# A change to a kernel

A Trainium2 kernel in Tile for eight cores. Each change is traced through the code before it is run; then its result is given, and at the end why.

## The inputs

From the reference program:

~~~python
kernel_name = 'mk_decoder_postln_d1_seqx_r4_5ae26f'
~~~

The reference program's inputs, by name, type and shape, before any split over the cores:

~~~text
x: bfloat16 [16, 112, 256]
ctx_768: bfloat16 [16, 375, 192]
L0_attn_Wq: bfloat16 [256, 256]
L0_attn_Wk: bfloat16 [256, 64]
L0_attn_Wv: bfloat16 [256, 64]
L0_attn_Wo: bfloat16 [256, 256]
L0_xattn_Wq: bfloat16 [256, 1024]
L0_xattn_Wk: bfloat16 [192, 1024]
L0_xattn_Wv: bfloat16 [192, 1024]
L0_xattn_Wout: bfloat16 [1024, 256]
L0_xattn_bout: bfloat16 [256]
L0_ffn_W1: bfloat16 [1024, 256]
L0_ffn_b1: bfloat16 [1024]
L0_ffn_W2: bfloat16 [256, 1024]
L0_ffn_b2: bfloat16 [256]
~~~

## The kernel

This version passes the check below.

~~~python
import concourse.bass as bass
from concourse import mybir
FP = mybir.dt.float32
BF = mybir.dt.bfloat16
AF = mybir.ActivationFunctionType
ALU = mybir.AluOpType
ENG = mybir.EngineType
ALL8 = ("core_a", "core_b", "hbm")
NKEY = 6000
NKT = 47
XSCALE = 1.5 / (128 ** 0.5)
CHUNKS = [3, 3, 3, 3, 2]
QT0 = [0, 3, 6, 9, 12]
UNITS = [([0, 1], 96, 0), ([2, 3], 96, 96), ([4], 32, 192)]
def input_shard_spec():
    return {
        "x": (ALL8, None, None),
        "ctx_768": (ALL8, None, None),
        "L0_xattn_Wq": (None, ALL8),
        "L0_xattn_Wk": (None, ALL8),
        "L0_xattn_Wv": (None, ALL8),
    }
def kernel(tc, ins, outs):
    nc = tc.nc
    with (
        tc.sbuf_pool(name="const", bufs=1) as cp,
        tc.sbuf_pool(name="pp", bufs=3) as pp,
        tc.sbuf_pool(name="small", bufs=2) as sm,
        tc.psum_pool(name="ps", bufs=3) as ps,
        tc.psum_pool(name="om", bufs=1) as pom,
    ):
        def const(name, shape, dt=BF):
            return cp.tile(shape, dt, name=name)
        CA = const("CA", [128, 2, 8, 375])
        CB = const("CB", [128, 8, 375])
        XG = [const(f"XG{b}", [128, 8, 2, 112]) for b in range(2)]
        OG = [const(f"OG{u}", [128, 8, t]) for u, (_, t, _) in enumerate(UNITS)]
        FG = [const(f"FG{u}", [t, 8, 256]) for u, (_, t, _) in enumerate(UNITS)]
        shared = [CA, CB, *XG, *OG, *FG]
        with tc.collective(
            replica_groups=[list(range(8))], shared_outs=[t[:] for t in shared], sems=14
        ) as cc:
            sems = list(cc.sems)
            def gather(dst, src):
                s = sems.pop(0)
                inc = cc.remote_dma_broadcast_einops(dst, src, remote_sem=s, repeat="R p f -> S p R f")
                cc.wait_inc(s, inc, acquire=[dst])
            def a2a(dst, src):
                s = sems.pop(0)
                inc = cc.remote_dma_broadcast_einops(dst, src, remote_sem=s, rearrange="R p (S f) -> S p R f")
                cc.wait_inc(s, inc, acquire=[dst])
            with tc.manual_schedule(engines={ENG.PE, ENG.DVE, ENG.Activation, ENG.Pool}):
                _body(tc, nc, ins, outs[0], const, pp, sm, ps, pom, CA, CB, XG, OG, FG, gather, a2a)
def _body(tc, nc, ins, out, const, pp, sm, ps, pom, CA, CB, XG, OG, FG, gather, a2a):
    mm = nc.tensor.matmul
    cl = const("cl", [125, 6, 192])
    ctx_v = ins["ctx_768"].rearrange("b s c -> (b s) c").rearrange("(p i) c -> p i c", i=6)
    nc.scalar.dma_start(out=cl[:], in_=ctx_v)
    xs = const("xs", [112, 2, 256])
    nc.sync.dma_start(out=xs[:], in_=ins["x"].rearrange("b t e -> t b e"))
    wq = const("wq", [128, 2, 256])
    nc.sync.dma_start(out=wq[:], in_=ins["L0_attn_Wq"].rearrange("(k p) n -> p k n", p=128))
    wk = const("wk", [128, 2, 64])
    nc.sync.dma_start(out=wk[:], in_=ins["L0_attn_Wk"].rearrange("(k p) n -> p k n", p=128))
    wv = const("wv", [128, 2, 64])
    nc.sync.dma_start(out=wv[:], in_=ins["L0_attn_Wv"].rearrange("(k p) n -> p k n", p=128))
    ident = const("ident", [128, 128])
    nc.gpsimd.memset(ident[:], 0.0)
    nc.gpsimd.affine_select(
        out=ident[:], in_=ident[:], compare_op=ALU.not_equal, fill=1.0, base=0,
        pattern=[[-1, 128]], channel_multiplier=1,
    )
    wkx = const("wkx", [128, 3, 128])
    wvx = const("wvx", [128, 4, 128])
    for t, n in ((wkx, "L0_xattn_Wk"), (wvx, "L0_xattn_Wv")):
        nc.gpsimd.memset(t[64:128, 1, :], 0.0)
        nc.gpsimd.memset(t[0:64, 2, :], 0.0)
        nc.sync.dma_start(out=t[:, 0, :], in_=ins[n][0:128, :])
        nc.sync.dma_start(out=t[0:64, 1, :], in_=ins[n][128:192, :])
        nc.sync.dma_start(out=t[64:128, 2, :], in_=ins[n][128:192, :])
    nc.gpsimd.tensor_copy(wvx[0:64, 3, :], wvx[0:64, 1, :])
    nc.gpsimd.tensor_copy(wvx[64:128, 3, :], wvx[64:128, 2, :])
    wo = const("wo", [128, 2, 256])
    nc.sync.dma_start(out=wo[:], in_=ins["L0_attn_Wo"].rearrange("(k p) n -> p k n", p=128))
    wqx = const("wqx", [128, 2, 128])
    nc.sync.dma_start(out=wqx[:], in_=ins["L0_xattn_Wq"].rearrange("(k p) n -> p k n", p=128))
    w1 = const("w1", [128, 8, 256])
    nc.sync.dma_start(out=w1[:], in_=ins["L0_ffn_W1"].rearrange("(k p) n -> p k n", p=128))
    w2 = const("w2", [128, 2, 1024])
    nc.sync.dma_start(out=w2[:], in_=ins["L0_ffn_W2"].rearrange("(k p) n -> p k n", p=128))
    wout = const("wout", [128, 8, 256])
    nc.sync.dma_start(out=wout[:], in_=ins["L0_xattn_Wout"].rearrange("(h p) n -> p h n", p=128))
    warm = const("warm", [1, 2], FP)
    nc.vector.memset(warm[:], 0.0)
    nc.scalar.activation(warm[:], warm[:], AF.Exp)
    wkp = const("wkp", [128, 2, 4, 32])
    nc.vector.memset(wkp[:], 0.0)
    wqp = const("wqp", [128, 2, 4, 4, 32])
    nc.vector.memset(wqp[:], 0.0)
    CBf = CB[:].rearrange("p r k -> p (r k)")
    CAf = CA[:].rearrange("p x r k -> p (x r k)")
    neghalf = const("neghalf", [128, 1], FP)
    nc.gpsimd.memset(neghalf[:], -0.5)
    va = const("va", [112, 2, 4, 17])
    nc.gpsimd.memset(va[:, :, :, 16:17], 1.0)
    V = const("V", [128, NKT, 129])
    nc.gpsimd.memset(V[:, :, 128:129], 1.0)
    ones_sq = const("ones_sq", [128, 128], FP)
    nc.gpsimd.memset(ones_sq[:], 1.0)
    b1p = const("b1p", [128, 128])
    b2p = const("b2p", [128, 256])
    bop = const("bop", [128, 256])
    for t in (b1p, b2p, bop):
        nc.gpsimd.memset(t[:], 0.0)
    nc.sync.dma_start(out=b1p[0:8, :], in_=ins["L0_ffn_b1"].rearrange("(f p) -> f p", p=128))
    nc.sync.dma_start(out=b2p[0:1, :], in_=ins["L0_ffn_b2"][:].unsqueeze(0))
    nc.sync.dma_start(out=bop[0:1, :], in_=ins["L0_xattn_bout"][:].unsqueeze(0))
    sel = const("sel", [128, 8, 96])
    e0 = const("e0", [128, 96])
    OM = [pom.tile([128, 512], FP, name=f"om{i}") for i in range(2)]
    mcur = [OM[1], OM[0]]
    def mbank(dt=FP):
        return mcur[0][:] if dt == FP else mcur[0][:].bitcast(dt)
    def obank(dt=FP):
        return mcur[1][:] if dt == FP else mcur[1][:].bitcast(dt)
    def ln_a(src, t):
        st = sm.tile([128, 6], FP, name="st")
        nc.vector.bn_stats(st[:t], src)
        mv = sm.tile([128, 2], FP, name="mv")
        nc.vector.bn_aggr(mv[:t], st[:t])
        ve = sm.tile([128, 1], FP, name="ve")
        nc.vector.tensor_scalar(ve[:t], mv[:t, 1:2], 1e-5, None, op0=ALU.add)
        rs = sm.tile([128, 1], FP, name="rs")
        nc.gpsimd.tensor_tensor(rs[:t], ve[:t], neghalf[:t], op=ALU.pow)
        return mv, rs
    def ln_b(src, t, dst, mvrs):
        mv, rs = mvrs
        nc.vector.tensor_scalar(dst, src, mv[:t, 0:1], rs[:t], op0=ALU.subtract, op1=ALU.mult)
    def ln(src, t, dst):
        ln_b(src, t, dst, ln_a(src, t))
    la = [const(f"la{p}", [128, 3, 125]) for p in range(2)]
    lb = const("lb", [128, 3, 125])
    clf = cl[:].rearrange("p i c -> p (i c)")
    for p in range(2):
        ct = ps.tile([128, 2, 1024], BF, name="s")
        for i in range(3):
            nc.tensor.transpose(ct[:, 0, i * 126 : i * 126 + 125], cl[:, 3 * p + i, 0:128], ident[:125, :125])
        for i in range(3):
            c0 = (3 * p + i) * 192 + (128 if p == 0 else 64)
            nc.tensor.transpose(ct[:, 1, i * 126 : i * 126 + 125], clf[:, c0 : c0 + 128], ident[:125, :125])
        r = slice(64 * p, 64 * p + 64)
        nc.vector.tensor_copy(la[p][:], ct[:, 0, 0:378].rearrange("p (i k) -> p i k", k=126)[:, :, 0:125])
        nc.scalar.copy(lb[r], ct[r, 1, 0:378].rearrange("p (i k) -> p i k", k=126)[:, :, 0:125])
        gather(CA[:, p], la[p][:].rearrange("p i k -> p (i k)"))
    gather(CB[:], lb[:].rearrange("p i k -> p (i k)"))
    for e in range(2):
        nc.vector.tensor_copy(wqp[:, e, :, :, 0:16], wq[:, e, :].rearrange("p (g j d) -> p j g d", g=4, j=4))
    nc.vector.tensor_copy(wkp[:, :, :, 0:16], wk[:].rearrange("p e (g d) -> p e g d", g=4))
    xT = const("xT", [128, 2, 224])
    xt = mbank(BF)[:, 0:448].rearrange("p (e t) -> p e t", e=2)
    for b in range(2):
        for e in range(2):
            nc.tensor.transpose(xt[:, e, b * 112 : b * 112 + 112], xs[:, b, e * 128 : e * 128 + 128], ident[:112, :112])
    nc.vector.tensor_copy(xT[:], xt)
    kv = obank()
    for e in range(2):
        mm(kv[:, 0:224], lhsT=wkp[:, e].rearrange("p g d -> p (g d)"), rhs=xT[:, e, :], start=e == 0, stop=e == 1)
    qs = ps.tile([128, 2, 512], FP, name="s")
    for j in range(4):
        for e in range(2):
            mm(qs[:, j // 2, (j % 2) * 224 : (j % 2) * 224 + 224],
               lhsT=wqp[:, e, j].rearrange("p g d -> p (g d)"), rhs=xT[:, e, :], start=e == 0, stop=e == 1)
    for b in range(2):
        for e in range(2):
            mm(kv[:112, 224 + 64 * b : 288 + 64 * b], lhsT=xT[:, e, b * 112 : b * 112 + 112], rhs=wv[:, e, :],
               start=e == 0, stop=e == 1)
    kT = const("kT", [128, 224])
    nc.scalar.copy(kT[:], kv[:, 0:224])
    qT = const("qT", [128, 4, 224])
    nc.vector.tensor_copy(qT[:, 0:2, :], qs[:, 0, 0:448].rearrange("p (j t) -> p j t", j=2))
    nc.scalar.copy(qT[:, 2:4, :], qs[:, 1, 0:448].rearrange("p (j t) -> p j t", j=2))
    nc.vector.tensor_copy(va[:, :, :, 0:16], kv[:112, 224:352].rearrange("p (b g d) -> p b g d", b=2, g=4))
    x1T = const("x1T", [128, 2, 2, 112])
    PT = []
    def self_s(b):
        P = pp.tile([112, 4, 4, 112], BF, name="PT")
        for gp in range(2):
            s = ps.tile([112, 2, 512], FP, name="s")
            for gi in range(2):
                g = 2 * gp + gi
                mm(s[:, gi, 0:448], lhsT=kT[32 * g : 32 * g + 16, b * 112 : b * 112 + 112],
                   rhs=qT[32 * g : 32 * g + 16, :, b * 112 : b * 112 + 112], start=True, stop=True)
            nc.scalar.activation(P[:, 2 * gp : 2 * gp + 2], s[:, :, 0:448].rearrange("p g (j t) -> p g j t", j=4),
                                 AF.Exp, scale=0.25)
        PT.append(P)
    AVT = []
    def self_av(b):
        if not AVT:
            AVT.append(ps.tile([112, 2, 512], FP, name="s"))
        o = AVT[0][:, b, 0:272].rearrange("p (h d) -> p h d", h=16)
        for h in range(16):
            mm(o[:, h, :], lhsT=PT[b][:, h // 4, h % 4, :], rhs=va[:, b, h // 4, :], start=True, stop=True)
        rec = sm.tile([112, 16], FP, name="rec")
        nc.vector.reciprocal(rec[:], o[:, :, 16])
        on = sm.tile([112, 16, 16], BF, name="on")
        nc.vector.tensor_tensor(on[:], o[:, :, 0:16], rec[:].unsqueeze(2).to_broadcast([112, 16, 16]), op=ALU.mult)
        return on
    def self_o(b, on):
        ot = mbank(BF)[:, 0:224].rearrange("p (e t) -> p e t", e=2)
        for e in range(2):
            nc.tensor.transpose(ot[:, e, :], on[:].rearrange("p h d -> p (h d)")[:, e * 128 : e * 128 + 128], ident[:112, :112])
        oT = sm.tile([128, 2, 112], BF, name="oT")
        nc.vector.tensor_copy(oT[:], ot)
        return oT
    def self_y(b, oT):
        y = obank()[:112, 256 * b : 256 * b + 256]
        for e in range(2):
            mm(y[:, e * 128 : e * 128 + 128], lhsT=xT[:, e, b * 112 : b * 112 + 112], rhs=ident[:], start=e == 0,
               stop=False, skip_group_check=True)
        for e in range(2):
            mm(y, lhsT=oT[:, e, :], rhs=wo[:, e, :], start=False, stop=e == 1, skip_group_check=True)
        return y
    def self_n(y, st):
        x1 = sm.tile([112, 256], BF, name="x1")
        ln_b(y, 112, x1[:], st)
        return x1
    def self_t(b, x1):
        t = mbank(BF)[:, 0:224].rearrange("p (e t) -> p e t", e=2)
        for e in range(2):
            nc.tensor.transpose(t[:, e, :], x1[:, e * 128 : e * 128 + 128], ident[:112, :112])
        nc.vector.tensor_copy(x1T[:, b], t)
        gather(XG[b][:].rearrange("p R e t -> p R (e t)"), x1T[:, b].rearrange("p e t -> p (e t)"))
    w1T = const("w1T", [128, 2, 1024])
    w2T = const("w2T", [128, 8, 256])
    KT = const("KT", [128, NKEY])
    ev = [0]
    def evac(dst, src):
        ev[0] += 1
        if ev[0] > 5 and ev[0] % 2:
            nc.vector.tensor_copy(dst, src)
        else:
            nc.scalar.copy(dst, src)
    def k_proj(g):
        s = ps.tile([128, 2, 512], FP, name="s")
        for i in range(2):
            c0 = (2 * g + i) * 500
            h = c0 // 3000
            mm(s[:, i, 0:500], lhsT=wkx[:, 0, :], rhs=CAf[:, c0 : c0 + 500], start=True, stop=False)
            mm(s[:, i, 0:500], lhsT=wkx[:, 1 + h, :], rhs=CBf[:, c0 - 3000 * h : c0 - 3000 * h + 500], start=False, stop=True)
        evac(KT[:, g * 1000 : g * 1000 + 1000].rearrange("p (i k) -> p i k", i=2), s[:, :, 0:500])
    def v_proj(g):
        s = ps.tile([128, 2, 4, 128], FP, name="s")
        kts = list(range(8 * g, min(8 * g + 8, NKT)))
        for i, kt in enumerate(kts):
            c0 = kt * 128
            n = min(128, NKEY - c0)
            d = s[:, i // 4, i % 4, :]
            mm(d[:n], lhsT=CAf[:, c0 : c0 + n], rhs=wvx[:, 0, :], start=True, stop=False)
            if c0 < 3000 < c0 + n:
                z = const("cbmix", [128, n])
                nc.gpsimd.memset(z[:], 0.0)
                nc.gpsimd.tensor_copy(z[0:64, 0 : 3000 - c0], CBf[0:64, c0:3000])
                nc.gpsimd.tensor_copy(z[64:128, 3000 - c0 : n], CBf[64:128, 0 : c0 + n - 3000])
                mm(d[:n], lhsT=z[:], rhs=wvx[:, 3, :], start=False, stop=True)
            else:
                h = c0 // 3000
                mm(d[:n], lhsT=CBf[:, c0 - 3000 * h : c0 - 3000 * h + n], rhs=wvx[:, 1 + h, :], start=False, stop=True)
        nf = len([kt for kt in kts if kt < NKT - 1])
        src = s[:].rearrange("p a b d -> p (a b) d")
        evac(V[:, 8 * g : 8 * g + nf, 0:128], src[:, 0:nf, :])
        if nf < len(kts):
            nc.vector.tensor_copy(V[:112, NKT - 1, 0:128], src[:112, nf, :])
    self_s(0)
    self_s(1)
    on0 = self_av(0)
    k_proj(0)
    oT0 = self_o(0, on0)
    on1 = self_av(1)
    y0 = self_y(0, oT0)
    st0 = ln_a(y0, 112)
    k_proj(1)
    oT1 = self_o(1, on1)
    v_proj(0)
    y1 = self_y(1, oT1)
    x10 = self_n(y0, st0)
    st1 = ln_a(y1, 112)
    v_proj(1)
    self_t(0, x10)
    x11 = self_n(y1, st1)
    k_proj(2)
    self_t(1, x11)
    v_proj(2)
    QT = const("QT", [128, 14, 8, 16])
    def q_proj(b, rg, tile):
        for e in range(2):
            mm(tile, lhsT=wqx[:, e, :], rhs=XG[b][:, rg * 4 : rg * 4 + 4, e, :], start=e == 0, stop=e == 1)
        src = tile.rearrange("p (r j t) -> p r j t", r=4, j=7)
        for r in range(4):
            nc.vector.tensor_copy(QT[:, b * 7 : b * 7 + 7, rg * 4 + r, :], src[:, r])
    for g in range(3, 6):
        k_proj(g)
        v_proj(g)
        if g == 3:
            s = ps.tile([128, 2, 512], FP, name="s")
            for rg in range(2):
                q_proj(0, rg, s[:, rg, 0:448])
    wabs = const("wabs", [128, 2], FP)
    def w_thr(i):
        w = (w1, w2)[i][:].rearrange("p a b -> p (a b)")
        nc.vector.tensor_reduce(wabs[:, i : i + 1], w, axis=mybir.AxisListType.X, op=ALU.add, apply_absolute_value=True)
    def w_consts():
        nc.vector.tensor_copy(sel[:], ident[:, 0:8].unsqueeze(2).to_broadcast([128, 8, 96]))
        nc.vector.tensor_copy(e0[:], ident[:, 0:1].to_broadcast([128, 96]))
    wt = [const(f"wt{i}", [128, 2048]) for i in range(2)]
    w1t = wt[0][:].rearrange("p (k f) -> p k f", k=2)
    w2t = wt[1][:].rearrange("p (f d) -> p f d", f=8)
    def w_tern():
        tot = mbank()[:, 0:2]
        mm(tot, lhsT=ones_sq[:], rhs=wabs[:], start=True, stop=True)
        thr = const("thr", [128, 2], FP)
        nc.vector.tensor_scalar(thr[:], tot, 1.0 / 262144.0, 1e-8, op0=ALU.mult, op1=ALU.max)
        tp = const("tp", [128, 2], FP)
        nc.vector.tensor_scalar(tp[:], thr[:], 0.5, None, op0=ALU.mult)
        tn = const("tn", [128, 2], FP)
        nc.vector.tensor_scalar(tn[:], thr[:], -0.5, None, op0=ALU.mult)
        for i, w in enumerate((w1T, w2T)):
            wf = w[:].rearrange("p a b -> p (a b)")
            a = const(f"wa{i}", [128, 2048])
            nc.vector.tensor_scalar(a[:], wf, tp[:, i : i + 1], -1.0, op0=ALU.is_gt, op1=ALU.add)
            nc.vector.scalar_tensor_tensor(wt[i][:], wf, tn[:, i : i + 1], a[:], op0=ALU.is_ge, op1=ALU.add)
    X1U, X2, X2T, HT, PRE = {}, {}, {}, {}, {}
    def u_gather(u):
        chs, t, t0 = UNITS[u]
        lh = const(f"x1u{u}", [128, 2, t])
        o = 0
        a = t0
        while a < t0 + t:
            b = a // 112
            z = min(t0 + t, (b + 1) * 112)
            nc.gpsimd.tensor_copy(lh[:, :, o : o + z - a], x1T[:, b, :, a - b * 112 : z - b * 112])
            o += z - a
            a = z
        X1U[u] = lh
    def wout_pre(u, m):
        chs, t, t0 = UNITS[u]
        mm(m[:t], lhsT=e0[:, :t], rhs=bop[:], start=True, stop=False, skip_group_check=True)
        for e in range(2):
            mm(m[:t, e * 128 : e * 128 + 128], lhsT=X1U[u][:, e, :], rhs=ident[:], start=False, stop=False,
               skip_group_check=True)
    def wout_main(u, m):
        chs, t, t0 = UNITS[u]
        for h in range(8):
            mm(m[:t], lhsT=OG[u][:, h, :], rhs=wout[:, h, :], start=False, stop=h == 7, skip_group_check=True)
        x2 = sm.tile([128, 256], BF, name="x2")
        ln(m[:t], t, x2[:t])
        X2[u] = x2
    def u_wout(u):
        m = mbank()[:, 0:256]
        wout_pre(u, m)
        wout_main(u, m)
    def u_x2t(u):
        chs, t, t0 = UNITS[u]
        mt = mbank(BF)[:, 0:256].rearrange("p (e t) -> p e t", e=2)
        for e in range(2):
            nc.tensor.transpose(mt[:, e, :t], X2[u][:t, e * 128 : e * 128 + 128], ident[:t, :t])
        X2T[u] = const(f"x2T{u}", [128, 2, t])
        nc.vector.tensor_copy(X2T[u][:], mt[:, :, :t])
    def ffn1_pre(u, f0, nf, hp):
        t = UNITS[u][1]
        mm(hp, lhsT=b1p[:], rhs=sel[:, f0 : f0 + nf, 0:t], start=True, stop=False, skip_group_check=True)
    def ffn1_main(u, f0, nf, hp):
        t = UNITS[u][1]
        for i in range(nf):
            f = f0 + i
            for e in range(2):
                mm(hp[:, i * t : i * t + t], lhsT=w1t[:, e, f * 128 : f * 128 + 128], rhs=X2T[u][:, e, :], start=False,
                   stop=i == nf - 1 and e == 1, skip_group_check=True)
    def u_ffn1(u, f0, nf):
        t = UNITS[u][1]
        if u not in PRE:
            PRE[u] = const(f"pre{u}", [128, 8, t], FP)
        hp = mbank()[:, 0 : nf * t]
        ffn1_pre(u, f0, nf, hp)
        ffn1_main(u, f0, nf, hp)
        nc.vector.tensor_copy(PRE[u][:, f0 : f0 + nf, :], hp.rearrange("p (f t) -> p f t", f=nf))
    def ffn2_pre(u, m):
        t = UNITS[u][1]
        mm(m[:t], lhsT=e0[:, :t], rhs=b2p[:], start=True, stop=False, skip_group_check=True)
        for e in range(2):
            mm(m[:t, e * 128 : e * 128 + 128], lhsT=X2T[u][:, e, :], rhs=ident[:], start=False, stop=False,
               skip_group_check=True)
    def ffn2_main(u, m):
        chs, t, t0 = UNITS[u]
        for f in range(8):
            mm(m[:t], lhsT=HT[u][:, f, :], rhs=w2t[:, f, :], start=False, stop=f == 7, skip_group_check=True)
        y = const(f"y3{u}", [t, 256])
        ln(m[:t], t, y[:])
        gather(FG[u][:], y[:])
        nc.sync.dma_start(out=out.rearrange("(R b) t e -> (b t) R e", b=2)[t0 : t0 + t], in_=FG[u][:])
    steps = []
    for c, n in enumerate(CHUNKS):
        for k in range(0, NKT, 2):
            steps.append((c, list(range(k, min(k + 2, NKT)))))
    Pt = {}
    ON = {}
    def do_s(i):
        c, kts = steps[i]
        w = CHUNKS[c] * 128
        s = ps.tile([128, 2, 512], FP, name="s")
        kn = 128
        for j, kt in enumerate(kts):
            kn = min(128, NKEY - kt * 128)
            mm(s[:kn, j, 0:w], lhsT=KT[:, kt * 128 : kt * 128 + kn],
               rhs=QT[:, QT0[c] : QT0[c] + CHUNKS[c]].rearrange("p j r t -> p (j r t)"), start=True, stop=True)
        p = pp.tile([128, 2, 384], BF, name="p")
        nc.scalar.activation(p[:kn, 0 : len(kts), 0:w], s[:kn, 0 : len(kts), 0:w], AF.Exp, scale=XSCALE)
        Pt[i] = p
    def do_av(i):
        c, kts = steps[i]
        n = CHUNKS[c]
        if kts[0] == 0:
            mcur[0], mcur[1] = OM[(c + 1) % 2], OM[c % 2]
        o = obank()[:, 0:387].rearrange("p (q d) -> p q d", q=3)
        p = Pt.pop(i)
        for j, kt in enumerate(kts):
            kn = min(128, NKEY - kt * 128)
            for q in range(n):
                mm(o[:, q, :], lhsT=p[:kn, j, q * 128 : q * 128 + 128], rhs=V[:kn, kt, :],
                   start=kt == 0 and q == 0, stop=kt == NKT - 1 and q == n - 1, skip_group_check=True)
        if kts[-1] == NKT - 1:
            rec = sm.tile([128, 3], FP, name="recx")
            nc.vector.reciprocal(rec[:, 0:n], o[:, 0:n, 128])
            on = sm.tile([128, 3, 128], BF, name="onx")
            nc.vector.tensor_tensor(on[:, 0:n], o[:, 0:n, 0:128], rec[:, 0:n].unsqueeze(2).to_broadcast([128, n, 128]),
                                    op=ALU.mult)
            ON[c] = on
    def c_send(c, bank=None):
        n = CHUNKS[c]
        t = (mbank(BF) if bank is None else bank)[:, 0:384].rearrange("p (q k) -> p q k", q=3)
        for q in range(n):
            nc.tensor.transpose(t[:, q, :], ON[c][:, q, :], ident[:])
        ot = sm.tile([128, 8, n, 16], BF, name=f"otx{n}")
        nc.vector.tensor_copy(ot[:].rearrange("p r q t -> p q r t"), t[:, 0:n, :].rearrange("p q (r t) -> p q r t", r=8))
        u = c // 2
        o = (c % 2) * 48
        a2a(OG[u][:, :, o : o + n * 16], ot[:].rearrange("p r n t -> p r (n t)").rearrange("p r x -> p (r x)"))
    hooks = {}
    def at(c, k, f, *a):
        hooks.setdefault((c, k), []).append((f, a))
    def q1(rg):
        q_proj(1, rg, mbank()[:, 0:448])
    def w_tm(k):
        t = mbank(BF)
        if k < 2:
            for f in range(8):
                nc.tensor.transpose(t[:, f * 128 : f * 128 + 128], w1[:, f, k * 128 : k * 128 + 128], ident[:])
            nc.vector.tensor_copy(w1T[:, k, :], t)
        else:
            k -= 2
            for f in range(8):
                nc.tensor.transpose(t[:, f * 128 : f * 128 + 128], w2[:, k, f * 128 : f * 128 + 128], ident[:])
            nc.vector.tensor_copy(w2T[:, :, k * 128 : k * 128 + 128], t.rearrange("p (f d) -> p f d", f=8))
    at(0, 4, q1, 0)
    at(0, 7, q1, 1)
    for k in range(4):
        at(0, 10 + 2 * k, w_tm, k)
    at(0, 9, w_consts)
    at(0, 11, w_thr, 0)
    at(0, 13, w_thr, 1)
    at(0, 20, w_tern)
    for u in range(3):
        at(1, 10 + u, u_gather, u)
    for c in range(4):
        at(c + 1, 3, c_send, c)
    for u, c in ((0, 2), (1, 4)):
        at(c, 10, u_wout, u)
        at(c, 13, u_x2t, u)
        at(c, 15, u_ffn1, u, 0, 4)
        at(c, 18, u_ffn1, u, 4, 4)
    do_s(0)
    do_s(1)
    for i in range(len(steps)):
        if i + 2 < len(steps):
            do_s(i + 2)
        do_av(i)
        c, kts = steps[i]
        for f, a in hooks.get((c, kts[0] // 2), []):
            f(*a)
    c_send(4)
    for u in range(2):
        HT[u] = const(f"hT{u}", [128, 8, UNITS[u][1]])
        nc.scalar.activation(HT[u][:], PRE[u][:], AF.Gelu)
    tb = ps.tile([128, 2, 512], FP, name="s")
    for u in range(2):
        ffn2_pre(u, tb[:, u, 0:256])
    tb2 = ps.tile([128, 2, 512], FP, name="s")
    wout_pre(2, tb2[:, 0, 0:256])
    ffn1_pre(2, 0, 8, tb2[:, 1, 0:256])
    for u in range(2):
        ffn2_main(u, tb[:, u, 0:256])
    wout_main(2, tb2[:, 0, 0:256])
    u_x2t(2)
    ffn1_main(2, 0, 8, tb2[:, 1, 0:256])
    HT[2] = const("hT2", [128, 8, 32])
    nc.scalar.activation(HT[2][:], tb2[:, 1, 0:256].rearrange("p (f t) -> p f t", f=8), AF.Gelu)
    tb3 = ps.tile([128, 2, 512], FP, name="s")
    ffn2_pre(2, tb3[:, 0, 0:256])
    ffn2_main(2, tb3[:, 0, 0:256])
~~~

## The check

Each version is built for the chip and then run in the instruction-level simulator with its race detector on. The run must end, and the outputs must be finite and agree with the reference within bounds. A version can fail by a data race, a semaphore race, a deadlock, NaN or inf, wrong values, a read of memory that it has not written, or a refusal by the build. The simulator fills memory that was never written with NaN and refuses most reads of bytes that still belong to an earlier tile. Tile gives a tile its slot at its first write; tiles of one tag take their slots in the order in which the code first writes them, while other ready work may be reordered; a deadlock over slots is found when the kernel is built. The race detector takes semaphore waits and drains, with what follows from them, as order. Queue order serves between TensorE's matmuls and transposes, except in the row-tile case below; on another engine it does not order a compute instruction's write after an earlier compute instruction's read, whatever the distance. It also counts as data races, when nothing orders them, two engines on one PSUM bank and 32-partition quadrant, reads included; two matmuls from different row tiles of one tiling mode into one bank and quadrant; and two Pool instructions in which different Q7 cores both read or both write the same 16 partitions, the cores being counted from each operand's start partition. A wait on an engine's compute instruction covers its earlier compute instructions. Most reads of SBUF or PSUM bytes last written under another tensor's name are refused, padding included.

## Change 1, to the kernel above

~~~diff
--- before.py
+++ after.py
@@ -9,6 +9,8 @@
 NKEY = 6000
 NKT = 47
 XSCALE = 1.5 / (128 ** 0.5)
+KP = [384, 366]
+KSPLIT = 8 * KP[0]
 CHUNKS = [3, 3, 3, 3, 2]
 QT0 = [0, 3, 6, 9, 12]
 UNITS = [([0, 1], 96, 0), ([2, 3], 96, 96), ([4], 32, 192)]
@@ -31,14 +33,14 @@
     ):
         def const(name, shape, dt=BF):
             return cp.tile(shape, dt, name=name)
-        CA = const("CA", [128, 2, 8, 375])
-        CB = const("CB", [128, 8, 375])
+        CA = const("CA", [128, NKEY])
+        CB = const("CB", [128, 8 * KP[0]])
         XG = [const(f"XG{b}", [128, 8, 2, 112]) for b in range(2)]
         OG = [const(f"OG{u}", [128, 8, t]) for u, (_, t, _) in enumerate(UNITS)]
         FG = [const(f"FG{u}", [t, 8, 256]) for u, (_, t, _) in enumerate(UNITS)]
         shared = [CA, CB, *XG, *OG, *FG]
         with tc.collective(
-            replica_groups=[list(range(8))], shared_outs=[t[:] for t in shared], sems=14
+            replica_groups=[list(range(8))], shared_outs=[t[:] for t in shared], sems=15
         ) as cc:
             sems = list(cc.sems)
             def gather(dst, src):
@@ -53,43 +55,46 @@
                 _body(tc, nc, ins, outs[0], const, pp, sm, ps, pom, CA, CB, XG, OG, FG, gather, a2a)
 def _body(tc, nc, ins, out, const, pp, sm, ps, pom, CA, CB, XG, OG, FG, gather, a2a):
     mm = nc.tensor.matmul
-    cl = const("cl", [125, 6, 192])
-    ctx_v = ins["ctx_768"].rearrange("b s c -> (b s) c").rearrange("(p i) c -> p i c", i=6)
-    nc.scalar.dma_start(out=cl[:], in_=ctx_v)
+    cl = [const(f"cl{p}", [128, 640]) for p in range(2)]
+    ctx_f = ins["ctx_768"].rearrange("b s c -> (b s) c")
     xs = const("xs", [112, 2, 256])
+    wq = const("wq", [128, 2, 256])
+    wk = const("wk", [128, 2, 64])
+    wv = const("wv", [128, 2, 64])
+    wkx = const("wkx", [128, 3, 128])
+    wvx = const("wvx", [128, 3, 128])
+    wo = const("wo", [128, 2, 256])
+    wqx = const("wqx", [128, 2, 128])
+    w1 = const("w1", [128, 8, 256])
+    w2 = const("w2", [128, 2, 1024])
+    wout = const("wout", [128, 8, 256])
+    k0 = 0
+    for p in range(2):
+        r = KP[p] // 3
+        eng = (nc.sync, nc.scalar)[p]
+        eng.dma_start(out=cl[p][:r, 0:576], in_=ctx_f[k0 : k0 + KP[p], :].rearrange("(p i) c -> p (i c)", i=3))
+        k0 += KP[p]
     nc.sync.dma_start(out=xs[:], in_=ins["x"].rearrange("b t e -> t b e"))
-    wq = const("wq", [128, 2, 256])
+    nc.scalar.dma_start(out=w1[:], in_=ins["L0_ffn_W1"].rearrange("(k p) n -> p k n", p=128))
     nc.sync.dma_start(out=wq[:], in_=ins["L0_attn_Wq"].rearrange("(k p) n -> p k n", p=128))
-    wk = const("wk", [128, 2, 64])
     nc.sync.dma_start(out=wk[:], in_=ins["L0_attn_Wk"].rearrange("(k p) n -> p k n", p=128))
-    wv = const("wv", [128, 2, 64])
     nc.sync.dma_start(out=wv[:], in_=ins["L0_attn_Wv"].rearrange("(k p) n -> p k n", p=128))
+    for t, n in ((wkx, "L0_xattn_Wk"), (wvx, "L0_xattn_Wv")):
+        nc.sync.dma_start(out=t[:, 0, :], in_=ins[n][0:128, :])
+        nc.sync.dma_start(out=t[0:64, 1, :], in_=ins[n][128:192, :])
+        nc.sync.dma_start(out=t[64:128, 2, :], in_=ins[n][128:192, :])
+    nc.sync.dma_start(out=wo[:], in_=ins["L0_attn_Wo"].rearrange("(k p) n -> p k n", p=128))
+    nc.sync.dma_start(out=wqx[:], in_=ins["L0_xattn_Wq"].rearrange("(k p) n -> p k n", p=128))
     ident = const("ident", [128, 128])
     nc.gpsimd.memset(ident[:], 0.0)
     nc.gpsimd.affine_select(
         out=ident[:], in_=ident[:], compare_op=ALU.not_equal, fill=1.0, base=0,
         pattern=[[-1, 128]], channel_multiplier=1,
     )
-    wkx = const("wkx", [128, 3, 128])
-    wvx = const("wvx", [128, 4, 128])
-    for t, n in ((wkx, "L0_xattn_Wk"), (wvx, "L0_xattn_Wv")):
+    nc.gpsimd.memset(cl[0][:, 576:640], 0.0)
+    for t in (wkx, wvx):
         nc.gpsimd.memset(t[64:128, 1, :], 0.0)
         nc.gpsimd.memset(t[0:64, 2, :], 0.0)
-        nc.sync.dma_start(out=t[:, 0, :], in_=ins[n][0:128, :])
-        nc.sync.dma_start(out=t[0:64, 1, :], in_=ins[n][128:192, :])
-        nc.sync.dma_start(out=t[64:128, 2, :], in_=ins[n][128:192, :])
-    nc.gpsimd.tensor_copy(wvx[0:64, 3, :], wvx[0:64, 1, :])
-    nc.gpsimd.tensor_copy(wvx[64:128, 3, :], wvx[64:128, 2, :])
-    wo = const("wo", [128, 2, 256])
-    nc.sync.dma_start(out=wo[:], in_=ins["L0_attn_Wo"].rearrange("(k p) n -> p k n", p=128))
-    wqx = const("wqx", [128, 2, 128])
-    nc.sync.dma_start(out=wqx[:], in_=ins["L0_xattn_Wq"].rearrange("(k p) n -> p k n", p=128))
-    w1 = const("w1", [128, 8, 256])
-    nc.sync.dma_start(out=w1[:], in_=ins["L0_ffn_W1"].rearrange("(k p) n -> p k n", p=128))
-    w2 = const("w2", [128, 2, 1024])
-    nc.sync.dma_start(out=w2[:], in_=ins["L0_ffn_W2"].rearrange("(k p) n -> p k n", p=128))
-    wout = const("wout", [128, 8, 256])
-    nc.sync.dma_start(out=wout[:], in_=ins["L0_xattn_Wout"].rearrange("(h p) n -> p h n", p=128))
     warm = const("warm", [1, 2], FP)
     nc.vector.memset(warm[:], 0.0)
     nc.scalar.activation(warm[:], warm[:], AF.Exp)
@@ -97,10 +102,6 @@
     nc.vector.memset(wkp[:], 0.0)
     wqp = const("wqp", [128, 2, 4, 4, 32])
     nc.vector.memset(wqp[:], 0.0)
-    CBf = CB[:].rearrange("p r k -> p (r k)")
-    CAf = CA[:].rearrange("p x r k -> p (x r k)")
-    neghalf = const("neghalf", [128, 1], FP)
-    nc.gpsimd.memset(neghalf[:], -0.5)
     va = const("va", [112, 2, 4, 17])
     nc.gpsimd.memset(va[:, :, :, 16:17], 1.0)
     V = const("V", [128, NKT, 129])
@@ -112,11 +113,19 @@
     bop = const("bop", [128, 256])
     for t in (b1p, b2p, bop):
         nc.gpsimd.memset(t[:], 0.0)
-    nc.sync.dma_start(out=b1p[0:8, :], in_=ins["L0_ffn_b1"].rearrange("(f p) -> f p", p=128))
-    nc.sync.dma_start(out=b2p[0:1, :], in_=ins["L0_ffn_b2"][:].unsqueeze(0))
-    nc.sync.dma_start(out=bop[0:1, :], in_=ins["L0_xattn_bout"][:].unsqueeze(0))
+    def late_loads():
+        for t in (w2, wout):
+            nc.vector.memset(t[0:1, 0, 0:2], 0.0)
+        nc.sync.dma_start(out=w2[:], in_=ins["L0_ffn_W2"].rearrange("(k p) n -> p k n", p=128))
+        nc.sync.dma_start(out=wout[:], in_=ins["L0_xattn_Wout"].rearrange("(h p) n -> p h n", p=128))
+        nc.sync.dma_start(out=b1p[0:8, :], in_=ins["L0_ffn_b1"].rearrange("(f p) -> f p", p=128))
+        nc.sync.dma_start(out=b2p[0:1, :], in_=ins["L0_ffn_b2"][:].unsqueeze(0))
+        nc.sync.dma_start(out=bop[0:1, :], in_=ins["L0_xattn_bout"][:].unsqueeze(0))
     sel = const("sel", [128, 8, 96])
     e0 = const("e0", [128, 96])
+    nc.vector.memset(CB[64:128, 8 * KP[1] : 8 * KP[0]], 0.0)
+    neghalf = const("neghalf", [128, 1], FP)
+    nc.gpsimd.memset(neghalf[:], -0.5)
     OM = [pom.tile([128, 512], FP, name=f"om{i}") for i in range(2)]
     mcur = [OM[1], OM[0]]
     def mbank(dt=FP):
@@ -128,9 +137,9 @@
         nc.vector.bn_stats(st[:t], src)
         mv = sm.tile([128, 2], FP, name="mv")
         nc.vector.bn_aggr(mv[:t], st[:t])
+        rs = sm.tile([128, 1], FP, name="rs")
         ve = sm.tile([128, 1], FP, name="ve")
         nc.vector.tensor_scalar(ve[:t], mv[:t, 1:2], 1e-5, None, op0=ALU.add)
-        rs = sm.tile([128, 1], FP, name="rs")
         nc.gpsimd.tensor_tensor(rs[:t], ve[:t], neghalf[:t], op=ALU.pow)
         return mv, rs
     def ln_b(src, t, dst, mvrs):
@@ -138,21 +147,25 @@
         nc.vector.tensor_scalar(dst, src, mv[:t, 0:1], rs[:t], op0=ALU.subtract, op1=ALU.mult)
     def ln(src, t, dst):
         ln_b(src, t, dst, ln_a(src, t))
-    la = [const(f"la{p}", [128, 3, 125]) for p in range(2)]
-    lb = const("lb", [128, 3, 125])
-    clf = cl[:].rearrange("p i c -> p (i c)")
+    la = [const(f"la{p}", [128, KP[p]]) for p in range(2)]
+    lb = const("lb", [128, KP[0]])
     for p in range(2):
+        r = KP[p] // 3
         ct = ps.tile([128, 2, 1024], BF, name="s")
         for i in range(3):
-            nc.tensor.transpose(ct[:, 0, i * 126 : i * 126 + 125], cl[:, 3 * p + i, 0:128], ident[:125, :125])
+            nc.tensor.transpose(ct[:, 0, i * r : i * r + r], cl[p][:r, i * 192 : i * 192 + 128], ident[:r, :r])
         for i in range(3):
-            c0 = (3 * p + i) * 192 + (128 if p == 0 else 64)
-            nc.tensor.transpose(ct[:, 1, i * 126 : i * 126 + 125], clf[:, c0 : c0 + 128], ident[:125, :125])
-        r = slice(64 * p, 64 * p + 64)
-        nc.vector.tensor_copy(la[p][:], ct[:, 0, 0:378].rearrange("p (i k) -> p i k", k=126)[:, :, 0:125])
-        nc.scalar.copy(lb[r], ct[r, 1, 0:378].rearrange("p (i k) -> p i k", k=126)[:, :, 0:125])
-        gather(CA[:, p], la[p][:].rearrange("p i k -> p (i k)"))
-    gather(CB[:], lb[:].rearrange("p i k -> p (i k)"))
+            c0 = i * 192 + (128 if p == 0 else 64)
+            nc.tensor.transpose(ct[:, 1, i * r : i * r + r], cl[p][:r, c0 : c0 + 128], ident[:r, :r])
+        h = slice(64 * p, 64 * p + 64)
+        nc.vector.tensor_copy(la[p][:], ct[:, 0, 0 : KP[p]])
+        nc.scalar.copy(lb[h, 0 : KP[p]], ct[h, 1, 0 : KP[p]])
+    CAv = [CA[:, 0:KSPLIT].rearrange("p (r k) -> p r k", r=8), CA[:, KSPLIT:NKEY].rearrange("p (r k) -> p r k", r=8)]
+    CBv = [CB[64 * p : 64 * p + 64, 0 : 8 * KP[p]].rearrange("p (r k) -> p r k", r=8) for p in range(2)]
+    gather(CAv[0], la[0][:])
+    gather(CBv[0], lb[0:64, 0 : KP[0]])
+    gather(CBv[1], lb[64:128, 0 : KP[1]])
+    gather(CAv[1], la[1][:])
     for e in range(2):
         nc.vector.tensor_copy(wqp[:, e, :, :, 0:16], wq[:, e, :].rearrange("p (g j d) -> p j g d", g=4, j=4))
     nc.vector.tensor_copy(wkp[:, :, :, 0:16], wk[:].rearrange("p e (g d) -> p e g d", g=4))
@@ -232,6 +245,16 @@
         gather(XG[b][:].rearrange("p R e t -> p R (e t)"), x1T[:, b].rearrange("p e t -> p (e t)"))
     w1T = const("w1T", [128, 2, 1024])
     w2T = const("w2T", [128, 8, 256])
+    def w_tr(k, t, eng):
+        if k < 2:
+            for f in range(8):
+                nc.tensor.transpose(t[:, f * 128 : f * 128 + 128], w1[:, f, k * 128 : k * 128 + 128], ident[:])
+            eng(w1T[:, k, :], t)
+        else:
+            k -= 2
+            for f in range(8):
+                nc.tensor.transpose(t[:, f * 128 : f * 128 + 128], w2[:, k, f * 128 : f * 128 + 128], ident[:])
+            eng(w2T[:, :, k * 128 : k * 128 + 128], t.rearrange("p (f d) -> p f d", f=8))
     KT = const("KT", [128, NKEY])
     ev = [0]
     def evac(dst, src):
@@ -240,14 +263,19 @@
             nc.vector.tensor_copy(dst, src)
         else:
             nc.scalar.copy(dst, src)
+    def proj_cols(c0, n):
+        h = 0 if c0 < KSPLIT else 1
+        return ((CA[:, c0 : c0 + n], 0), (CB[:, c0 - h * KSPLIT : c0 - h * KSPLIT + n], 1 + h))
     def k_proj(g):
         s = ps.tile([128, 2, 512], FP, name="s")
+        w = 0
         for i in range(2):
-            c0 = (2 * g + i) * 500
-            h = c0 // 3000
-            mm(s[:, i, 0:500], lhsT=wkx[:, 0, :], rhs=CAf[:, c0 : c0 + 500], start=True, stop=False)
-            mm(s[:, i, 0:500], lhsT=wkx[:, 1 + h, :], rhs=CBf[:, c0 - 3000 * h : c0 - 3000 * h + 500], start=False, stop=True)
-        evac(KT[:, g * 1000 : g * 1000 + 1000].rearrange("p (i k) -> p i k", i=2), s[:, :, 0:500])
+            c0 = (2 * g + i) * 512
+            n = min(512, NKEY - c0)
+            w += n
+            for k, (r, wi) in enumerate(proj_cols(c0, n)):
+                mm(s[:, i, 0:n], lhsT=wkx[:, wi, :], rhs=r, start=k == 0, stop=k == 1)
+        evac(KT[:, g * 1024 : g * 1024 + w], s[:].rearrange("p i k -> p (i k)")[:, 0:w])
     def v_proj(g):
         s = ps.tile([128, 2, 4, 128], FP, name="s")
         kts = list(range(8 * g, min(8 * g + 8, NKT)))
@@ -255,27 +283,22 @@
             c0 = kt * 128
             n = min(128, NKEY - c0)
             d = s[:, i // 4, i % 4, :]
-            mm(d[:n], lhsT=CAf[:, c0 : c0 + n], rhs=wvx[:, 0, :], start=True, stop=False)
-            if c0 < 3000 < c0 + n:
-                z = const("cbmix", [128, n])
-                nc.gpsimd.memset(z[:], 0.0)
-                nc.gpsimd.tensor_copy(z[0:64, 0 : 3000 - c0], CBf[0:64, c0:3000])
-                nc.gpsimd.tensor_copy(z[64:128, 3000 - c0 : n], CBf[64:128, 0 : c0 + n - 3000])
-                mm(d[:n], lhsT=z[:], rhs=wvx[:, 3, :], start=False, stop=True)
-            else:
-                h = c0 // 3000
-                mm(d[:n], lhsT=CBf[:, c0 - 3000 * h : c0 - 3000 * h + n], rhs=wvx[:, 1 + h, :], start=False, stop=True)
+            for k, (r, wi) in enumerate(proj_cols(c0, n)):
+                mm(d[:n], lhsT=r, rhs=wvx[:, wi, :], start=k == 0, stop=k == 1)
         nf = len([kt for kt in kts if kt < NKT - 1])
         src = s[:].rearrange("p a b d -> p (a b) d")
         evac(V[:, 8 * g : 8 * g + nf, 0:128], src[:, 0:nf, :])
         if nf < len(kts):
             nc.vector.tensor_copy(V[:112, NKT - 1, 0:128], src[:112, nf, :])
     self_s(0)
+    w_tr(0, obank(BF), nc.vector.tensor_copy)
     self_s(1)
+    late_loads()
     on0 = self_av(0)
-    k_proj(0)
+    w_tr(1, obank(BF), nc.vector.tensor_copy)
     oT0 = self_o(0, on0)
     on1 = self_av(1)
+    k_proj(0)
     y0 = self_y(0, oT0)
     st0 = ln_a(y0, 112)
     k_proj(1)
@@ -314,20 +337,23 @@
     wt = [const(f"wt{i}", [128, 2048]) for i in range(2)]
     w1t = wt[0][:].rearrange("p (k f) -> p k f", k=2)
     w2t = wt[1][:].rearrange("p (f d) -> p f d", f=8)
-    def w_tern():
+    tpn = []
+    def w_thr2():
         tot = mbank()[:, 0:2]
         mm(tot, lhsT=ones_sq[:], rhs=wabs[:], start=True, stop=True)
         thr = const("thr", [128, 2], FP)
         nc.vector.tensor_scalar(thr[:], tot, 1.0 / 262144.0, 1e-8, op0=ALU.mult, op1=ALU.max)
-        tp = const("tp", [128, 2], FP)
-        nc.vector.tensor_scalar(tp[:], thr[:], 0.5, None, op0=ALU.mult)
-        tn = const("tn", [128, 2], FP)
-        nc.vector.tensor_scalar(tn[:], thr[:], -0.5, None, op0=ALU.mult)
-        for i, w in enumerate((w1T, w2T)):
-            wf = w[:].rearrange("p a b -> p (a b)")
-            a = const(f"wa{i}", [128, 2048])
-            nc.vector.tensor_scalar(a[:], wf, tp[:, i : i + 1], -1.0, op0=ALU.is_gt, op1=ALU.add)
-            nc.vector.scalar_tensor_tensor(wt[i][:], wf, tn[:, i : i + 1], a[:], op0=ALU.is_ge, op1=ALU.add)
+        for v in (0.5, -0.5):
+            t = const("tp" if v > 0 else "tn", [128, 2], FP)
+            nc.vector.tensor_scalar(t[:], thr[:], v, None, op0=ALU.mult)
+            tpn.append(t)
+        tpn.append([const(f"wa{i}", [128, 2048]) for i in range(2)])
+    def w_tern(i, q):
+        c = slice(q * 512, q * 512 + 512)
+        wf = (w1T, w2T)[i][:].rearrange("p a b -> p (a b)")
+        tp, tn, wa = tpn
+        nc.vector.tensor_scalar(wa[i][:, c], wf[:, c], tp[:, i : i + 1], -1.0, op0=ALU.is_gt, op1=ALU.add)
+        nc.vector.scalar_tensor_tensor(wt[i][:, c], wf[:, c], tn[:, i : i + 1], wa[i][:, c], op0=ALU.is_ge, op1=ALU.add)
     X1U, X2, X2T, HT, PRE = {}, {}, {}, {}, {}
     def u_gather(u):
         chs, t, t0 = UNITS[u]
@@ -351,13 +377,17 @@
         chs, t, t0 = UNITS[u]
         for h in range(8):
             mm(m[:t], lhsT=OG[u][:, h, :], rhs=wout[:, h, :], start=False, stop=h == 7, skip_group_check=True)
+        return ln_a(m[:t], t)
+    def wout_post(u, m, st):
+        t = UNITS[u][1]
         x2 = sm.tile([128, 256], BF, name="x2")
-        ln(m[:t], t, x2[:t])
+        ln_b(m[:t], t, x2[:t], st)
         X2[u] = x2
     def u_wout(u):
         m = mbank()[:, 0:256]
         wout_pre(u, m)
-        wout_main(u, m)
+        st = wout_main(u, m)
+        wout_post(u, m, st)
     def u_x2t(u):
         chs, t, t0 = UNITS[u]
         mt = mbank(BF)[:, 0:256].rearrange("p (e t) -> p e t", e=2)
@@ -393,8 +423,11 @@
         chs, t, t0 = UNITS[u]
         for f in range(8):
             mm(m[:t], lhsT=HT[u][:, f, :], rhs=w2t[:, f, :], start=False, stop=f == 7, skip_group_check=True)
+        return ln_a(m[:t], t)
+    def unit_out(u, m, st):
+        chs, t, t0 = UNITS[u]
         y = const(f"y3{u}", [t, 256])
-        ln(m[:t], t, y[:])
+        ln_b(m[:t], t, y[:], st)
         gather(FG[u][:], y[:])
         nc.sync.dma_start(out=out.rearrange("(R b) t e -> (b t) R e", b=2)[t0 : t0 + t], in_=FG[u][:])
     steps = []
@@ -450,24 +483,18 @@
     def q1(rg):
         q_proj(1, rg, mbank()[:, 0:448])
     def w_tm(k):
-        t = mbank(BF)
-        if k < 2:
-            for f in range(8):
-                nc.tensor.transpose(t[:, f * 128 : f * 128 + 128], w1[:, f, k * 128 : k * 128 + 128], ident[:])
-            nc.vector.tensor_copy(w1T[:, k, :], t)
-        else:
-            k -= 2
-            for f in range(8):
-                nc.tensor.transpose(t[:, f * 128 : f * 128 + 128], w2[:, k, f * 128 : f * 128 + 128], ident[:])
-            nc.vector.tensor_copy(w2T[:, :, k * 128 : k * 128 + 128], t.rearrange("p (f d) -> p f d", f=8))
+        w_tr(k, mbank(BF), nc.vector.tensor_copy)
     at(0, 4, q1, 0)
     at(0, 7, q1, 1)
-    for k in range(4):
+    for k in range(2, 4):
         at(0, 10 + 2 * k, w_tm, k)
     at(0, 9, w_consts)
     at(0, 11, w_thr, 0)
     at(0, 13, w_thr, 1)
-    at(0, 20, w_tern)
+    at(0, 20, w_thr2)
+    for i in range(2):
+        for q in range(4):
+            at(1, 6 + 8 * i + 2 * q, w_tern, i, q)
     for u in range(3):
         at(1, 10 + u, u_gather, u)
     for c in range(4):
@@ -491,18 +518,23 @@
         HT[u] = const(f"hT{u}", [128, 8, UNITS[u][1]])
         nc.scalar.activation(HT[u][:], PRE[u][:], AF.Gelu)
     tb = ps.tile([128, 2, 512], FP, name="s")
-    for u in range(2):
-        ffn2_pre(u, tb[:, u, 0:256])
     tb2 = ps.tile([128, 2, 512], FP, name="s")
-    wout_pre(2, tb2[:, 0, 0:256])
-    ffn1_pre(2, 0, 8, tb2[:, 1, 0:256])
-    for u in range(2):
-        ffn2_main(u, tb[:, u, 0:256])
-    wout_main(2, tb2[:, 0, 0:256])
+    mA, mB, mC, hC = tb[:, 0, 0:256], tb[:, 1, 0:256], tb2[:, 0, 0:256], tb2[:, 1, 0:256]
+    wout_pre(2, mC)
+    ffn1_pre(2, 0, 8, hC)
+    ffn2_pre(0, mA)
+    ffn2_pre(1, mB)
+    sA = ffn2_main(0, mA)
+    sC = wout_main(2, mC)
+    unit_out(0, mA, sA)
+    ffn2_main_b = ffn2_main(1, mB)
+    wout_post(2, mC, sC)
     u_x2t(2)
-    ffn1_main(2, 0, 8, tb2[:, 1, 0:256])
+    ffn1_main(2, 0, 8, hC)
     HT[2] = const("hT2", [128, 8, 32])
-    nc.scalar.activation(HT[2][:], tb2[:, 1, 0:256].rearrange("p (f t) -> p f t", f=8), AF.Gelu)
+    nc.scalar.activation(HT[2][:], hC.rearrange("p (f t) -> p f t", f=8), AF.Gelu)
+    unit_out(1, mB, ffn2_main_b)
     tb3 = ps.tile([128, 2, 512], FP, name="s")
     ffn2_pre(2, tb3[:, 0, 0:256])
-    ffn2_main(2, tb3[:, 0, 0:256])
+    st = ffn2_main(2, tb3[:, 0, 0:256])
+    unit_out(2, tb3[:, 0, 0:256], st)
~~~

### Trace

1. Hunks in order.
   - Constants `KP = [384, 366]`, `KSPLIT = 3072`.
   - `CA` becomes [128, 6000], `CB` [128, 3072], and `sems=15`.
   - `cl` is split into two [128, 640] tiles. Loads are reordered over the SP and ACT queues, `wvx` loses its fourth block, and `cl[0][:, 576:640]` is zeroed on Pool.
   - `late_loads` holds w2, wout and the biases.
   - There is a memset of `CB[64:128, 2928:3072]`, and `neghalf` moves.
   - `rs` and `ve` swap their tile() order.
   - The context transposes use stride r. Four gathers replace three.
   - `w_tr` is factored out, and w1 is transposed early in `obank`.
   - `k_proj` works in 512 columns, and `v_proj` loses `cbmix`.
   - `w_tern` is cut into eight hooks.
   - `ln` is split in `wout_main` and `ffn2_main`, and the tail is reordered.

2. Context load. Each core holds 6000/8 = 750 keys, and 384 + 366 = 750. For p=0, r=128 rows of 3 keys (576 elements) come from rows 0..383. For p=1, r=122 rows come from 384..749. Both the destination `cl[p][:r, 0:576]` and the source are r × 576.

3. Does any transpose read unwritten bytes of `cl`? For p=0, `c0 = i*192 + 128` gives 128, 320, 512, so the last read is columns 512:640. Columns 576:640 are zeroed on all 128 partitions by `nc.gpsimd.memset(cl[0][:, 576:640], 0.0)`. For p=1, c0 is 64, 256, 448, ending at 576, and only rows 0:122 are read, which is exactly what was loaded. The memset and the DMA write disjoint columns. No NaN enters.

4. Are the transposes' PSUM slots sound? The old code padded 125 to 126. The Trainium skill's PSUM page says a 2-byte transpose writes pairs as 4-byte words, so an odd count or an unaligned start loses neighbours. Here the counts are 128 and 122, both even, with starts 0/128/256 and 0/122/244, which are byte offsets 0/244/488 for p=1: all multiples of 4. The largest extent is 384 × 2 = 768 bytes of a bank. Dropping the pad column is covered by the even counts.

5. Channels of `lb`. For p=0, transposed rows 0:64 are channels 128:192, copied to `lb[0:64, 0:384]`. For p=1, columns start at channel 64, so rows 64:128 are channels 128:192, copied to `lb[64:128, 0:366]`. The gathers read exactly those two pieces. `lb[64:128, 366:384]` is never written and never read.

6. Gather shapes and semaphores. `CAv[0]` is [128, 8, 384] from la[0] [128, 384]. `CAv[1]` covers 3072:6000 = 2928 = 8 × 366. `CBv[0]` is [64, 8, 384], and `CBv[1]` is [64, 8, 366] at partitions 64:128. Pops: 4 context + 2 XG + 5 a2a + 3 FG = 14 of 15. The old code popped 13 of 14, so the one spare is retained. Each gather has its own semaphore, and every core pops in the same order.

7. Who writes each byte of `CB` before `proj_cols` reads it? For h=0, all 128 partitions are read over columns 0:3072. Partitions 0:64 come from `CBv[0]`. Partitions 64:128 hold `CBv[1]` in 0:2928, and the rest is zeroed by `nc.vector.memset(CB[64:128, 8 * KP[1] : 8 * KP[0]], 0.0)`. For h=1 the columns are 0:2928, within both pieces. Remote writes never touch the zeroed columns, so memset and arrival do not meet. Each `wait_inc` acquires its own dst, and an h=0 read overlaps both views and so depends on both.

8. Do the weights cancel the foreign half? Block 1 has rows 64:128 zero and block 2 has rows 0:64 zero, by the memsets kept for `(wkx, wvx)`. The DMAs fill the complementary halves. The foreign data is finite, so it contributes 0. The lost `wvx` block 3 was used only by `cbmix`, which is gone because 3072 = 24 × 128 and no key tile straddles the split.

9. `k_proj` trips. g=0: c0 0 and 512, w=1024. g=3: c0 = 3072, h=1, CB column 0. g=5: c0 5120 with n=512, then 5632 with n=368; w=880 and KT gets 5120:6000. A 512-column fp32 output is exactly one 2 KiB bank. The flattened `[0:w]` reads 512 of bank 0 then 368 of bank 1, all written. `v_proj` kt=46: c0=5888, n=112, CB columns 2816:2928. K and V share one key permutation, so attention is unchanged.

10. Early `w_tr` on `obank`. At that time `mcur` is [OM[1], OM[0]], so it writes all 2048 bytes of OM[0], which held `kv`. Is `kv` still needed? Its readers, the `kT` and `va` copies, come earlier, and Tile orders the overwrite after them. `w_tr(1)` follows the DVE copy of `w_tr(0)` by the same tracking. `self_y(0)` then starts with `start=True` over 112 partitions, clearing the bits in all four quadrants, so its e=1 matmul overwrites. Nothing stale is summed.

11. Late loads. w2 and wout get a two-element DVE memset, then a full DMA that must follow it. First reads: `w_thr(1)` at (0,13), `w_tm(2)` at (0,14), wout at chunk 2. All come later in the text than `late_loads()`. Could SP waiting on DVE form a cycle? The DVE work ahead needs x, Wq, Wk, Wv and the context on SP, and w1 on ACT, none of which needs those late DMAs. The bias DMAs follow the Pool memsets of the same tiles. No cycle appears.

12. Slots of "s". `k_proj(0)` moved after `self_av(1)`, so AVT is filled and drained earlier than before, with three slots. In the tail `tb2` is written before `tb`, but slots go by first write, and two tiles plus `tb3` fit three slots. The OM tiles are separate.

13. Ternary hooks. `w_thr2` at (0,20) fills `tpn` with tp, tn and the wa list. `w_tern` runs at (1,6..12) for w1 and (1,14..20) for w2. All hook indices are below 24. Four slices of 512 cover 2048. First use of `w1t` is (2,15). w1T came from the prologue and w2T from (0,14) and (0,16). The values are as before.

14. Tail statistics with `small` bufs=2. Does delaying `ln_b` overrun mv or rs? Order: A allocated, C allocated, A read in `unit_out(0)`, B takes A's slot, C read in `wout_post`, B read in `unit_out(1)`, then unit 2. At most two are live, and each release precedes the next need in DVE order. Neither a wrong slot nor a deadlock follows.

15. Tail PSUM. mA, mB, mC and hC occupy four distinct banks, each opened by its own `start=True`. DVE reads of mA run beside PE writes into other banks only; same-bank pairs are ordered by Tile. `X2T[2]` exists before `ffn1_main` and `ffn2_pre(2)`.

16. Pool. `neghalf` is written before the first `pow`. The new cl memset shares no bytes with another Pool write, and two copies with shifted start partitions were removed. SBUF growth is a few hundred bytes.

17. Weighing. No fault was followed to a failure. The riskiest new access is the h=0 read of `CB[64:128, 2928:3072]`, closed by the DVE memset in step 7. What remains open is whether the broadcast helper takes 64-partition pieces starting at partition 64; the Trainium skill does not say, and the printed lines show no bar. The forecast is a pass.

Verdict before the run: it passes the check (chance of passing: 82 in 100).

### Result

The version passed the check.

## Why change 1 passed

A near version read memory that it had not written, or went out of bounds:

~~~text
concourse.bass_interp.WorkerFailure: Worker process crashed during simulation: 1 (exit code 1), 2 (exit code 1), 3 (exit code 1), 4 (exit code 1), 5 (exit code 1), 6 (exit code 1), 7 (exit code 1), 8 (exit code 1)
Worker 1 raised RuntimeError: Attempt to read data for sbuf tensor CB_110 (id: 7) accessed memory that's partially uninitialized
(The other workers' errors are in this exception's `raised`, and on stderr.)
~~~

From that version to this one:

~~~diff
--- before.py
+++ after.py
@@ -124,4 +124,5 @@
     sel = const("sel", [128, 8, 96])
     e0 = const("e0", [128, 96])
+    nc.vector.memset(CB[64:128, 8 * KP[1] : 8 * KP[0]], 0.0)
     neghalf = const("neghalf", [128, 1], FP)
     nc.gpsimd.memset(neghalf[:], -0.5)
~~~

It holds because every byte of `CB` that a projection reads has a writer. `proj_cols` takes all 128 partitions of `CB` for h=0, over columns 0:3072. Partitions 64:128 receive only `CBv[1]`, which is 8 × 366 = 2928 columns wide. The 144 columns 2928:3072 there are nobody's second-half keys, yet the matmuls with weight block 1 still read them.

`nc.vector.memset(CB[64:128, 8 * KP[1] : 8 * KP[0]], 0.0)` writes exactly that rectangle. Rows 64:128 of block 1 are zero, so the product is unaffected; but zero weights do not excuse the read, and a NaN there would survive multiplication by zero.

The near version lacks only this line. All eight workers crashed, and the one error printed in full, worker 1's, says "sbuf tensor CB_110 ... partially uninitialized". The message does not name the reader. Likely it is `k_proj(2)`, whose second half reads columns 2560:3072 and is written before `v_proj(2)`, whose tiles 22 and 23 reach the same gap. The deciding rule, that a matmul operand must be fully written, comes from the check and the message. The remote pushes never cover the gap, so the memset cannot erase gathered data. What a chip would do without the line is not run.

The trace in hindsight. The forecast was right. Step 7 decided it, with step 8 on the weights.

Step 7, "an h=0 read overlaps both views": tile kt=23 reads columns 2944:3072, which miss `CBv[1]` (it ends at 2928); there the memset is the writer.

Step 11, "context on SP": only `cl[0]` is; `cl[1]` loads through `nc.scalar`.

Step 16, "two copies with shifted start partitions": this holds only as two copies that start at partition 64. Four Pool copies went in all, and each had equal input and output partitions.

Step 16, "SBUF growth is a few hundred bytes": unpadded, +144 (CB) +256 (cl) +18 (lb) −256 (wvx) −256 (cbmix) = −94 bytes per partition.

The pass settles step 17's doubt for the simulator: gathers of 64 partitions starting at 64 are accepted.

To carry over. When a gathered buffer is split into unequal parts stacked on different partitions and read at full height, check that the shorter part's tail is written before the first read, even where the weights on it are zero.
